# A change to a kernel

A Trainium2 kernel in Tile. Each change is traced through the code before it is run; then its result is given, and at the end why.

## The inputs

From the reference program:

~~~python
kernel_name = 'mk_adaln_d1_jaxref_r4_9a39cb'
~~~

The reference program's inputs, by name, type and shape:

~~~text
L0_attn_x: float32 [2, 1024, 1024]
L0_attn_wq: float32 [1024, 1024]
L0_attn_wk: float32 [1024, 1024]
L0_attn_wv: float32 [1024, 1024]
L0_attn_wo: float32 [1024, 1024]
L0_ffn_W_base: float32 [1024, 1024]
L0_ffn_b_base: float32 [1024]
L0_ffn_W_gate: float32 [8, 1024]
L0_ffn_W_thr: float32 [1024]
L0_ffn_b_thr: float32 [1]
L0_ffn_A_w: float32 [8, 16, 1024]
L0_ffn_B_w: float32 [8, 1024, 16]
L0_c: float32 [2, 1024]
L0_wmod: float32 [1024, 6144]
~~~

## The kernel

This version passes the check below. Parts that the changes do not touch are left out, as marked.

~~~python
import math
from contextlib import ExitStack
import concourse.bass as bass
import concourse.tile as tile
from concourse import mybir
from concourse.masks import make_identity
from concourse._compat import with_exitstack
F32 = mybir.dt.float32
F32R = mybir.dt.float32r
BF16 = mybir.dt.bfloat16
AF = mybir.ActivationFunctionType
ALU = mybir.AluOpType
AX = mybir.AxisListType
PSUM = mybir.MemoryType.PSUM if hasattr(mybir, "MemoryType") else bass.MemoryType.PSUM
DRAM = bass.MemoryType.DRAM
P = 128
D = 1024
NB = 2
S = 1024
KB = 8
NG = 8
CH = 512
SCALE = 1.0 / math.sqrt(32.0)
# ... lines 24 to 30 stand in the diff
    ctx: ExitStack,
    tc: tile.TileContext,
    x: bass.AP,
    wqkv: bass.AP,
    wo: bass.AP,
    wf: bass.AP,
    wfz: bass.AP,
    bw: bass.AP,
    cT: bass.AP,
    wmod: bass.AP,
    bbase: bass.AP,
    bthr: bass.AP,
    ropec: bass.AP,
    ropes: bass.AP,
    out: bass.AP,
):
    nc = tc.nc
    PE, ACT, DVE, POOL = nc.tensor, nc.scalar, nc.vector, nc.gpsimd
    dma = nc.sync.dma_start
    cp = ctx.enter_context(tc.tile_pool(name="cp", bufs=1))
    dr = ctx.enter_context(tc.tile_pool(name="dr", bufs=1, space=DRAM))
    ps = ctx.enter_context(tc.tile_pool(name="ps", bufs=1, space=PSUM))
    ACT.preload_act_table_set("natural_log_exp_and_others")
# ... lines 54 to 111 stand in the diff
            out=maskb[:, S - P :], in_=maskb[:, S - P :], pattern=[[-1, P]],
            compare_op=ALU.is_ge, fill=NEG, base=0, channel_multiplier=1,
        )
        maskt = ap.tile([P, P], BF16, name="maskt")
        POOL.memset(maskt, 0.0)
        POOL.affine_select(
            out=maskt, in_=maskt, pattern=[[1, P]],
            compare_op=ALU.is_ge, fill=NEG, base=0, channel_multiplier=-1,
        )
        rc = ap.tile([P, S], F32, name="rc")
        rs = ap.tile([P, S], F32, name="rs")
        KSt = [
            [ap.tile([98, 4, CH], F32R, name=f"ks_{i}_{c}") for c in range(2)] for i in range(2)
        ]
# ... lines 126 to 220 stand in the diff
                for wi, xi in ((0, 0), (0, 1), (1, 0)):
                    yield
                    PE.matmul(
# ... lines 224 to 245 stand in the diff
                parts = (hi, hi, lo)
            else:
                dst = KSt[n % 2][c]
                parts = (hi, lo, hi)
            for j, s in enumerate(parts):
                for h in range(4):
                    dma(
# ... lines 253 to 258 stand in the diff
            ls = ap.tile([P, 16], F32, name=f"ls_{n}_{c}", tag="ls", bufs=2)
            for i in range(4):
                keys = (4 * c + i + 1) * P
                for h in range(4):
                    yield
                    s1 = ps.tile([P, S], F32, name=f"s1_{n}_{c}_{i}_{h}", tag="s1", bufs=2)
                    for kc in range(c + 1):
                        lim = min(CH, keys - kc * CH)
                        wd = max(lim, 256)
                        PE.matmul(
                            s1[:, kc * CH : kc * CH + wd],
                            q[0:96, h, i * P : (i + 1) * P],
                            KSt[n % 2][kc][0:96, h, 0:wd],
                            start=True, stop=True,
                        )
                    col = h * 4 + i
                    DVE.tensor_tensor_reduce(
                        out=s1[:, 0:keys], in0=s1[:, 0:keys], in1=maskb[:, S - keys :],
# ... lines 277 to 307 stand in the diff
            pv = ps.tile([P, CH], F32, name=f"pv_{n}_{c}", tag="pv")
            nk = 4 * c + 4
            def values(kb, pt, q0):
                for h in range(4):
                    PE.matmul(
                        pv[32 * h : 32 * h + 32, q0:],
                        V[n, kb // 4][:, kb % 4, 32 * h : 32 * h + 32],
# ... lines 315 to 334 stand in the diff
                        KSt[n % 2][kb // 4][:, h, (kb % 4) * P : (kb % 4 + 1) * P],
                        q[:, h, m0:], start=True, stop=True,
                    )
# ... lines 338 to 361 stand in the diff
            return gen
        def step(gen, k):
# ... lines 364 to 406 stand in the diff
        bt = fp.tile([P, 1], F32, name="bt")
        dma(bt, bthr)
        wz_cols = ((0, NF, 0), (NF, NF, 1), (2 * NF, 256, 2))
        st = {}
        def wo_block(t):
            b, tb = t // 8, t % 8
            c, o = tb // 4, (tb % 4) * P
            if tb == 0:
# ... lines 415 to 421 stand in the diff
            for j in range(2):
                y = ps.tile([P, CH], F32, name=f"y_{t}_{j}", tag="s2", bufs=2)
                i = 0
                for kb in range(KB):
                    for wi, xi in ((0, 0), (1, 0), (0, 1)):
                        PE.matmul(
                            y, at[:, xi, kb, :], wo_t[j][:, wi, kb, :],
                            start=(i == 0), stop=(i == 23),
                        )
                        i += 1
                yg = fp.tile([P, CH], F32, name=f"yg_{t}_{j}", tag="yg", bufs=2)
                sl = slice(j * CH, (j + 1) * CH)
                DVE.tensor_tensor(yg, y, st["ga", b][:, sl], ALU.mult)
                POOL.tensor_tensor(xt[:, sl], xt[:, sl], yg, ALU.add)
            st["x1", t] = xt
            xn = fp.tile([P, D], F32, name=f"xn_{t}", tag="ot", bufs=2)
            layernorm(fp, xn, xt, f"f{t}")
# ... lines 439 to 449 stand in the diff
            hT = st["hT", t]
            z = ps.tile([P, CH], F32, name=f"z_{t}", tag="pv")
            xy = ps.tile([P, 2, CH], F32, name=f"xy_{t}", tag="s1", bufs=2)
            accs = [xy[:, 0], xy[:, 1], z]
            def main(acc, wt, width):
                i = 0
                for kb in range(KB):
                    for wi, xi in ((0, 0), (1, 0), (0, 1)):
                        PE.matmul(
                            acc[:, 0:width], hT[:, xi, kb, :], wt[:, wi, kb, :],
                            start=(i == 0), stop=False, skip_group_check=True,
                        )
                        i += 1
            main(z, wz_t, ZC)
            hg = fp.tile([P, 138], F32, name=f"hg_{t}", tag="hg", bufs=2)
            ACT.copy(hg, z[:, 256:ZC])
            sm = fp.tile([P, 8], F32, name=f"sm_{t}", tag="sm", bufs=2)
            gt = fp.tile([P, 8], F32, name=f"gt_{t}", tag="gt", bufs=2)
            lgt = hg[:, 128:136]
            DVE.tensor_reduce(out=sm[:, 0:1], in_=lgt, axis=AX.X, op=ALU.max, negate=True)
            ACT.activation(gt, lgt, AF.Exp, bias=sm[:, 0:1], accum_out=sm[:, 1:2])
            DVE.tensor_tensor(sm[:, 2:3], hg[:, 136:137], bt, ALU.add)
            ACT.activation(sm[:, 3:4], sm[:, 2:3], AF.Exp, scale=-1.0)
            DVE.tensor_scalar(sm[:, 3:4], sm[:, 3:4], 1.0, None, ALU.add)
            DVE.reciprocal(sm[:, 3:4], sm[:, 3:4])
            DVE.tensor_scalar(sm[:, 3:4], sm[:, 3:4], 0.125, None, ALU.mult)
            DVE.reciprocal(sm[:, 1:2], sm[:, 1:2])
            DVE.tensor_scalar(gt, gt, sm[:, 1:2], sm[:, 3:4], ALU.mult, ALU.subtract)
            DVE.tensor_scalar(gt, gt, 0.0, None, ALU.max)
            DVE.tensor_reduce(out=sm[:, 4:5], in_=gt, axis=AX.X, op=ALU.add)
            DVE.tensor_scalar(sm[:, 5:6], sm[:, 4:5], 0.0, None, ALU.is_equal)
            DVE.tensor_tensor(sm[:, 4:5], sm[:, 4:5], sm[:, 5:6], ALU.add)
            DVE.reciprocal(sm[:, 4:5], sm[:, 4:5])
            DVE.tensor_scalar(gt, gt, sm[:, 4:5], 2.0, ALU.mult, ALU.mult)
            hw = fp.tile([P, 8, 16], F32, name=f"hw_{t}", tag="hw", bufs=2)
            DVE.tensor_tensor(
                hw, hg[:, 0:128].rearrange("p (e r) -> p e r", e=8),
                gt.rearrange("p (e o) -> p e o", o=1).broadcast_to([P, 8, 16]), ALU.mult,
            )
            main(accs[0], wf_t[0], NF)
            main(accs[1], wf_t[1], NF)
            st["hw", t] = (hw, accs)
        def moe_block(t):
            b, tb = t // 8, t % 8
            hw, accs = st["hw", t]
            pt = ps.tile([P, P], F32, name=f"hp_{t}", tag="pj")
            PE.transpose(pt, hw.rearrange("p e r -> p (e r)"), ident)
            ht = fp.tile([P, 2, P], F32R, name=f"ht_{t}", tag="ht", bufs=2)
            DVE.tensor_copy(ht[:, 0, :], pt)
            DVE.tensor_tensor(ht[:, 1, :], pt, ht[:, 0, :].bitcast(F32), ALU.subtract)
            ot = fp.tile([P, D], F32, name=f"ot_{t}", tag="ot", bufs=2)
            for off, width, a in wz_cols:
                for i, (wi, xi) in enumerate(((0, 0), (1, 0), (0, 1))):
                    PE.matmul(
                        accs[a][:, 0:width], ht[:, xi, :], bw_h[:, wi, off : off + width],
                        start=False, stop=(i == 2), skip_group_check=True,
                    )
                sl = slice(off, off + width)
                DVE.tensor_tensor(ot[:, sl], accs[a][:, 0:width], bb[:, sl], ALU.add)
                POOL.tensor_tensor(ot[:, sl], ot[:, sl], st["gb", b][:, sl], ALU.mult)
                POOL.tensor_tensor(ot[:, sl], ot[:, sl], st["x1", t][:, sl], ALU.add)
            dma(out[b, tb * P : (tb + 1) * P, :], ot)
        NT = 16
        wo_block(0)
        tr_block(0)
        for t in range(NT):
            if t + 1 < NT:
                wo_block(t + 1)
            ffn_block(t)
            if t + 1 < NT:
                tr_block(t + 1)
            moe_block(t)
def _layout(inp):
    import numpy as np
    f = lambda n: np.asarray(inp["L0_" + n])
    ac = np.ascontiguousarray
    wqkv = np.stack([f("attn_" + n) for n in ("wq", "wk", "wv")])
    wqkv = wqkv.reshape(3, KB, P, NG, P).transpose(0, 3, 2, 1, 4)
    wo = f("attn_wo").reshape(KB, P, 2, CH).transpose(2, 1, 0, 3)
    wbT = f("ffn_W_base").T
    aT = f("ffn_A_w").reshape(P, D).T
    rest = np.concatenate(
        [
            wbT[:, 2 * NF :], aT, f("ffn_W_gate").T, f("ffn_W_thr")[:, None],
            np.zeros((D, 1), np.float32),
# ... lines 535 to 537 left out
    wf = wbT[:, : 2 * NF].reshape(KB, P, 2, NF).transpose(2, 1, 0, 3)
    wfz = rest.reshape(KB, P, ZC).transpose(1, 0, 2)
    bw = f("ffn_B_w").transpose(0, 2, 1).reshape(P, D)
    cT = f("c").reshape(NB, KB, P).transpose(2, 1, 0)
# ... lines 542 to 546 left out
    ropec = np.tile(cos, (4, 1)).astype(np.float32)
    ropes = np.tile(sin, (4, 1)).astype(np.float32)
    arrs = [
        f("attn_x"), wqkv, wo, wf, wfz, bw, cT, f("wmod"),
        np.broadcast_to(f("ffn_b_base"), (P, D)),
        np.broadcast_to(f("ffn_b_thr"), (P, 1)), ropec, ropes,
    ]
    return [ac(a) for a in arrs]
def kernel(**inputs):
# ... lines 556 to 560 left out
    for i, a in enumerate(_layout(inputs)):
        arrays[f"in_{i}_dram"] = a
        args.append(
            nc.dram_tensor(f"in_{i}_dram", a.shape, mybir.dt.from_np(a.dtype), kind="ExternalInput").ap()
        )
    args.append(nc.dram_tensor("out_0_dram", (NB, S, D), F32, kind="ExternalOutput").ap())
# ... lines 567 to 570 left out
~~~

## The check

Each version is built for the chip and then run in the instruction-level simulator with its race detector on. The run must end, and the outputs must be finite and agree with the reference within bounds. A version can fail by a data race, a semaphore race, a deadlock, NaN or inf, wrong values, a read of memory that it has not written, or a refusal by the build. The simulator fills memory that was never written with NaN and refuses most reads of bytes that still belong to an earlier tile. Tile gives a tile its slot at its first write; tiles of one tag take their slots in the order in which the code first writes them, while other ready work may be reordered; a deadlock over slots is found when the kernel is built.

## Change 1, to the kernel above

~~~diff
--- before.py
+++ after.py
@@ -24,7 +24,7 @@
 EPS = 1e-5
 NEG = -1e30
 ZC = 394
-DEL, LT, VT, PVT, FT = 6, 2, 1, 0, 15
+DEL, FO, RT = 7, 3, 3
 NF = 384
 @with_exitstack
 def adaln_block_kernel(
@@ -54,58 +54,131 @@
     ident = cp.tile([P, P], F32, name="ident")
     make_identity(nc, ident)
     modc = cp.tile([P, 4, KB, NB], F32, name="modc")
+    cst = cp.tile([P, KB, 32], F32, name="cst")
     aT_d = dr.tile([NB, 2, P, 2, NG, CH], F32, name="aT_d")
+    xs_d = dr.tile([2, P, 2, KB, CH], F32, name="xs_d")
     g_d = dr.tile([4, D], F32, name="g_d")
-    def split_rows(dst_hi, dst_lo, src, eng_hi, eng_lo):
-        if eng_hi is ACT:
-            ACT.copy(dst_hi, src)
-        else:
-            eng_hi.tensor_copy(dst_hi, src)
-        eng_lo.tensor_tensor(dst_lo, src, dst_hi.bitcast(F32), ALU.subtract)
-    def rstd_of(pool, mv, tag):
-        v = pool.tile([P, 1], F32, name="v_" + tag, tag="st_v", bufs=2)
-        DVE.tensor_scalar(v, mv[:, 1:2], EPS, None, ALU.add)
-        y = pool.tile([P, 1], F32, name="y_" + tag, tag="st_y", bufs=2)
-        ACT.activation(y, v, AF.Ln)
-        ACT.activation(y, y, AF.Exp, scale=-0.5)
-        t = pool.tile([P, 1], F32, name="t_" + tag, tag="st_t", bufs=2)
-        for _ in range(2):
-            DVE.tensor_tensor(t, y, y, ALU.mult)
-            DVE.tensor_tensor(t, t, v, ALU.mult)
-            DVE.tensor_scalar(t, t, -0.5, 1.5, ALU.mult, ALU.add)
-            DVE.tensor_tensor(y, y, t, ALU.mult)
-        return y
-    def layernorm(pool, dst, src, tag):
+    def split(dst_hi, dst_lo, src, lo_eng):
+        DVE.tensor_copy(dst_hi, src)
+        lo_eng.tensor_tensor(dst_lo, src, dst_hi.bitcast(F32), ALU.subtract)
+    def ln_stats(pool, src, tag):
         st = pool.tile([P, 2, 6], F32, name="bst_" + tag, tag="st_b", bufs=2)
         for j in range(2):
             DVE.bn_stats(st[:, j, :], src[:, j * CH : (j + 1) * CH])
-        mv = pool.tile([P, 2], F32, name="mv_" + tag, tag="st_m", bufs=2)
-        DVE.bn_aggr(mv, st)
-        r = rstd_of(pool, mv, tag)
-        DVE.tensor_scalar(dst, src, mv[:, 0:1], r, ALU.subtract, ALU.mult)
-    def ln_transposed(pool, src, sa, ca, b, dst, tag, tags, ftag, fbufs, lo_eng):
-        for j in range(2):
-            pt = ps.tile([P, 4, P], F32, name=f"tr_{tag}_{j}", tag=tags[j % len(tags)])
-            for i in range(4):
-                kb = 4 * j + i
-                PE.transpose(pt[:, i, :], src[:, kb * P : (kb + 1) * P], ident)
-            full = pool.tile([P, 4, P], F32, name=f"fu_{tag}_{j}", tag=ftag, bufs=fbufs)
-            for i in range(4):
-                kb = 4 * j + i
-                if i % 2 == 0:
-                    ACT.activation(
-                        full[:, i, :], pt[:, i, :], AF.Identity,
-                        bias=modc[:, sa, kb, b : b + 1], scale=modc[:, ca, kb, b : b + 1],
-                    )
-                else:
-                    DVE.tensor_scalar(
-                        full[:, i, :], pt[:, i, :],
-                        modc[:, ca, kb, b : b + 1], modc[:, sa, kb, b : b + 1],
-                        ALU.mult, ALU.add,
-                    )
-            split_rows(dst(0, 4 * j), dst(1, 4 * j), full, DVE, lo_eng)
+        mv = pool.tile([P, 4], F32, name="mv_" + tag, tag="st_m", bufs=2)
+        DVE.bn_aggr(mv[:, 0:2], st)
+        DVE.tensor_scalar(mv[:, 1:2], mv[:, 1:2], EPS, None, ALU.add)
+        return mv
+    def ln_root(mv):
+        ACT.activation(mv[:, 2:3], mv[:, 1:2], AF.Ln)
+        ACT.activation(mv[:, 2:3], mv[:, 2:3], AF.Exp, scale=-0.5)
+    def ln_apply(mv, dst, src):
+        y, t = mv[:, 2:3], mv[:, 3:4]
+        DVE.scalar_tensor_tensor(t, y, mv[:, 1:2], y, ALU.mult, ALU.mult)
+        DVE.tensor_scalar(t, t, -0.5, 1.5, ALU.mult, ALU.add)
+        DVE.tensor_tensor(y, y, t, ALU.mult)
+        DVE.tensor_scalar(dst, src, mv[:, 0:1], y, ALU.subtract, ALU.mult)
+    def layernorm(pool, dst, src, tag):
+        mv = ln_stats(pool, src, tag)
+        ln_root(mv)
+        ln_apply(mv, dst, src)
+    def modulate(dst, src, sa, ca, kb, b, eng):
+        if eng is ACT:
+            ACT.activation(
+                dst, src, AF.Identity,
+                bias=modc[:, sa, kb, b : b + 1], scale=modc[:, ca, kb, b : b + 1],
+            )
+        else:
+            eng.tensor_scalar(
+                dst, src, modc[:, ca, kb, b : b + 1], modc[:, sa, kb, b : b + 1],
+                ALU.mult, ALU.add,
+            )
+    def transposes(name, src, j, tag, bufs=1):
+        pt = ps.tile([P, 4, P], F32, name=name, tag=tag, bufs=bufs)
+        for i in range(4):
+            k0 = (4 * j + i) * P
+            PE.transpose(pt[:, i, :], src[:, k0 : k0 + P], ident)
+        return pt
+    def mod_unit(pm, kb, wm):
+        for j in range(4):
+            PE.matmul(
+                pm[32 * j : 32 * j + 32, :], cst[:, kb, :], wm[:, j * CH : (j + 1) * CH],
+                start=(kb == 0), stop=(kb == KB - 1), tile_position=(0, 32 * j),
+            )
+    def mod_columns(mr, half, which, plus, tag, bufs):
+        pt = transposes(f"mt_{which}", mr, 0, tag, bufs)
+        for jj in range(2):
+            j = 2 * half + jj
+            DVE.tensor_scalar(
+                modc[:, which, 4 * jj : 4 * jj + 4, :], pt[:, :, 32 * j : 32 * j + NB],
+                plus, None, ALU.add,
+            )
+    def mod_gates(pool, tag, mr, half, row):
+        a = pool.tile([P, CH], F32, name=f"ga_{row}", tag=tag, bufs=2)
+        s = pool.tile([P, CH], F32, name=f"gs_{row}", tag=tag, bufs=2)
+        DVE.tensor_scalar(s, mr, 0.0, 2.0, ALU.is_ge, ALU.mult)
+        DVE.tensor_scalar(s, s, 1.0, None, ALU.subtract)
+        DVE.tensor_tensor(a, mr, s, ALU.mult)
+        DVE.tensor_scalar(a, a, 0.25, None, ALU.max)
+        DVE.tensor_tensor(a, a, s, ALU.mult)
+        for jj in range(2):
+            j = 2 * half + jj
+            dma(g_d[row : row + NB, jj * CH : (jj + 1) * CH], a[32 * j : 32 * j + NB, :])
+    def wm_load(pool, gr, kb, tag, bufs):
+        wm = pool.tile([P, 2048], F32, name=f"wm_{gr}_{kb}", tag=tag, bufs=bufs)
+        dma(wm, wmod[kb * P : (kb + 1) * P, gr * 2048 : (gr + 1) * 2048])
+        return wm
+    ra = ctx.enter_context(tc.tile_pool(name="ra", bufs=1, side="right"))
+    xT = {}
+    def x_tiles(b, c):
+        xT[b, c] = ra.tile([P, 2, KB, CH], F32R, name=f"xT_{b}_{c}", tag=f"xT{c}")
+    with ExitStack() as pctx:
+        pp = pctx.enter_context(tc.tile_pool(name="pp", bufs=1))
+        c_sb = pp.tile([P, KB, NB], F32, name="c_sb")
+        dma(c_sb, cT)
+        xts = [pp.tile([P, D], F32, name=f"x_0_{tb}", tag="xp", bufs=4) for tb in range(8)]
+        for tb in range(4):
+            dma(xts[tb], x[0, tb * P : (tb + 1) * P, :])
+        wms = [wm_load(pp, 0, kb, "wm", 4) for kb in range(KB)]
+        for tb in range(4, 8):
+            dma(xts[tb], x[0, tb * P : (tb + 1) * P, :])
+        e_sb = pp.tile([P, KB, NB], F32, name="e_sb")
+        ACT.activation(e_sb, c_sb, AF.Exp, scale=-1.0)
+        DVE.tensor_scalar(e_sb, e_sb, 1.0, None, ALU.add)
+        DVE.reciprocal(e_sb, e_sb)
+        DVE.memset(cst, 0.0)
+        DVE.tensor_tensor(cst[:, :, 0:NB], c_sb, e_sb, ALU.mult)
+        xn = [pp.tile([P, KB, CH], F32, name=f"xnT_{c}") for c in range(2)]
+        def normalise(c):
+            for tb in range(4 * c, 4 * c + 4):
+                layernorm(pp, xts[tb], xts[tb], f"0_{tb}")
+                o = (tb % 4) * P
+                for j in range(2):
+                    pt = transposes(f"tr_0_{tb}_{j}", xts[tb], j, "s1", 2)
+                    dst = xn[c][:, 4 * j : 4 * j + 4, o : o + P]
+                    if j == 0:
+                        ACT.copy(dst, pt)
+                    else:
+                        DVE.tensor_copy(dst, pt)
+        def apply_mod(c):
+            x_tiles(0, c)
+            for kb in range(KB):
+                modulate(xn[c][:, kb, :], xn[c][:, kb, :], 0, 1, kb, 0, DVE if kb % 2 else ACT)
+                split(xT[0, c][:, 0, kb, :], xT[0, c][:, 1, kb, :], xn[c][:, kb, :],
+                      POOL if kb % 3 == 2 else DVE)
+        normalise(0)
+        pm = ps.tile([P, CH], F32, name="pm_0", tag="pv")
+        for kb in range(KB):
+            mod_unit(pm, kb, wms[kb])
+        mr = pp.tile([P, CH], F32, name="mr_0")
+        DVE.tensor_copy(mr, pm)
+        mod_columns(mr, 1, 1, 1.0, "s2", 2)
+        mod_columns(mr, 0, 0, 0.0, "s2", 2)
+        apply_mod(0)
+        normalise(1)
+        apply_mod(1)
     with ExitStack() as actx:
-        ap = actx.enter_context(tc.tile_pool(name="ap", bufs=1))
+        ap = actx.enter_context(tc.tile_pool(name="ap", bufs=1, reuse_waits="tile"))
         maskb = ap.tile([P, S], BF16, name="maskb")
         POOL.memset(maskb, 0.0)
         POOL.affine_select(
@@ -126,95 +199,28 @@
         for i in range(2):
             for c in range(2):
                 POOL.memset(KSt[i][c][96:98].bitcast(F32), 1.0)
-        c_sb = ap.tile([P, KB, NB], F32, name="c_sb")
-        dma(c_sb, cT)
-        e_sb = ap.tile([P, KB, NB], F32, name="e_sb")
-        ACT.activation(e_sb, c_sb, AF.Exp, scale=-1.0)
-        DVE.tensor_scalar(e_sb, e_sb, 1.0, None, ALU.add)
-        DVE.reciprocal(e_sb, e_sb)
-        cst = ap.tile([P, KB, 32], F32, name="cst")
-        DVE.memset(cst, 0.0)
-        DVE.tensor_tensor(cst[:, :, 0:NB], c_sb, e_sb, ALU.mult)
-        def mod_group(gr):
-            pm = ps.tile([P, CH], F32, name=f"pm_{gr}", tag="pv")
-            for kb in range(KB):
-                wm = ap.tile([P, 2048], F32, name=f"wm_{gr}_{kb}", tag="pt", bufs=2)
-                dma(wm, wmod[kb * P : (kb + 1) * P, gr * 2048 : (gr + 1) * 2048])
-                for j in range(4):
-                    PE.matmul(
-                        pm[32 * j : 32 * j + 32, :], cst[:, kb, :], wm[:, j * CH : (j + 1) * CH],
-                        start=(kb == 0), stop=(kb == KB - 1), tile_position=(0, 32 * j),
-                    )
-            mr = ap.tile([P, CH], F32, name=f"mr_{gr}", tag="t1", bufs=2)
-            DVE.tensor_copy(mr, pm)
-            def columns(half, which, plus):
-                pt = ps.tile([P, 4, P], F32, name=f"mt_{gr}_{which}", tag="s2", bufs=2)
-                for t in range(4):
-                    PE.transpose(pt[:, t, :], mr[:, t * P : (t + 1) * P], ident)
-                for jj in range(2):
-                    j = 2 * half + jj
-                    DVE.tensor_scalar(
-                        modc[:, which, 4 * jj : 4 * jj + 4, :], pt[:, :, 32 * j : 32 * j + NB],
-                        plus, None, ALU.add,
-                    )
-            def gates(half, row):
-                a = ap.tile([P, CH], F32, name=f"ga_{gr}", tag="t2", bufs=2)
-                s = ap.tile([P, CH], F32, name=f"gs_{gr}", tag="t2", bufs=2)
-                DVE.tensor_scalar(s, mr, 0.0, 2.0, ALU.is_ge, ALU.mult)
-                DVE.tensor_scalar(s, s, 1.0, None, ALU.subtract)
-                DVE.tensor_tensor(a, mr, s, ALU.mult)
-                DVE.tensor_scalar(a, a, 0.25, None, ALU.max)
-                DVE.tensor_tensor(a, a, s, ALU.mult)
-                for jj in range(2):
-                    j = 2 * half + jj
-                    dma(
-                        g_d[row : row + NB, jj * CH : (jj + 1) * CH], a[32 * j : 32 * j + NB, :]
-                    )
-            if gr == 0:
-                columns(0, 0, 0.0)
-                columns(1, 1, 1.0)
-            elif gr == 1:
-                gates(0, 0)
-                columns(1, 2, 0.0)
-            else:
-                columns(0, 3, 1.0)
-                gates(1, 2)
-        xT = {}
-        def load_batch(b):
-            for c in range(2):
-                xT[b, c] = ap.tile([P, 2, KB, CH], F32R, name=f"xT_{b}_{c}", tag=f"xT{c}")
-            for tb in range(8):
-                xt = ap.tile([P, D], F32, name=f"x_{b}_{tb}", tag="wraw", bufs=2)
-                dma(xt, x[b, tb * P : (tb + 1) * P, :])
-                layernorm(ap, xt, xt, f"{b}_{tb}")
-                c, o = tb // 4, (tb % 4) * P
-                ln_transposed(
-                    ap, xt, 0, 1, b,
-                    lambda hl, k0: xT[b, c][:, hl, k0 : k0 + 4, o : o + P],
-                    f"{b}_{tb}", ["pj", "pj"], "t1", 2, POOL,
-                )
-        def load_w(n, w):
-            g = n % NG
-            raw = ap.tile([P, KB, P], F32, name=f"wr_{n}_{w}", tag="wraw", bufs=2)
-            dma(raw, wqkv[w, g])
-            wt = ap.tile([P, 2, KB, P], F32R, name=f"w_{n}_{w}", tag="w", bufs=3)
-            split_rows(wt[:, 0], wt[:, 1], raw, ACT, POOL)
-            return wt
-        QS, V, W = {}, {}, {}
-        later = []
-        def v_transpose(n, c, vt):
-            pt = ps.tile([P, 4, P], F32, name=f"vp_{n}_{c}", tag="s2", bufs=2)
-            for t in range(4):
-                PE.transpose(pt[:, t, :], vt[:, t * P : (t + 1) * P], ident)
-            V[n, c] = ap.tile([P, 4, P], F32, name=f"v_{n}_{c}", tag="v", bufs=4)
-            DVE.tensor_copy(V[n, c], pt)
+        NS = NB * NG
+        QS, V, W, RAW = {}, {}, {}, {}
         SWAP = [i ^ 1 for i in range(32)]
+        acts = {}
+        now = [0, 0]
+        def at(dt, pos, fn):
+            acts.setdefault((now[0] + dt, pos), []).append(fn)
+        def run(pos):
+            now[1] = pos
+            q = acts.get((now[0], pos), [])
+            while q:
+                q.pop(0)()
+        def fetch_w(n, w):
+            RAW[n, w] = ra.tile([P, KB, P], F32, name=f"wr_{n}_{w}", tag="wraw", bufs=2)
+            dma(RAW[n, w], wqkv[w, n % NG])
+        def split_w(n, w):
+            wt = ra.tile([P, 2, KB, P], F32R, name=f"w_{n}_{w}", tag="w", bufs=3)
+            split(wt[:, 0], wt[:, 1], RAW[n, w], POOL)
+            W[n, w] = wt
         def proj(n, w, c):
             b = n // NG
-            if (n, w) not in W:
-                W[n, w] = load_w(n, w)
-            wt = W[n, w]
-            xt = xT[b, c]
+            wt, xt = W[n, w], xT[b, c]
             pj = ps.tile([P, CH], F32, name=f"pj_{n}_{w}_{c}", tag="pj")
             i = 0
             for kb in range(KB):
@@ -224,22 +230,24 @@
                         pj, wt[:, wi, kb, :], xt[:, xi, kb, :], start=(i == 0), stop=(i == 23)
                     )
                     i += 1
+            at(1, 0, lambda: evac(n, w, c, pj))
+        def evac(n, w, c, pj):
+            t1 = ap.tile([P, CH], F32, name=f"t1_{n}_{w}_{c}", tag="t1", bufs=2)
+            ACT.copy(t1, pj)
             if w == 2:
-                vt = ap.tile([P, CH], F32, name=f"vt_{n}_{c}", tag="t1", bufs=2)
-                ACT.copy(vt, pj)
-                later.append((VT, lambda: v_transpose(n, c, vt)))
+                at(1, 4, lambda: v_transpose(n, c, t1))
                 return
             sl = slice(c * CH, (c + 1) * CH)
-            t1 = ap.tile([P, CH], F32, name=f"t1_{n}_{w}_{c}", tag="t1", bufs=2)
             t2 = ap.tile([P, CH], F32, name=f"t2_{n}_{w}_{c}", tag="t2", bufs=2)
             DVE.stream_shuffle(t2, pj, SWAP)
-            ACT.copy(t1, pj)
+            POOL.tensor_tensor(t2, t2, rs[:, sl], ALU.mult)
             POOL.tensor_tensor(t1, t1, rc[:, sl], ALU.mult)
-            POOL.tensor_tensor(t2, t2, rs[:, sl], ALU.mult)
             POOL.tensor_tensor(t1, t1, t2, ALU.add)
+            at(RT, 3, lambda: stack(n, w, c, t1))
+        def stack(n, w, c, t1):
             hi = ap.tile([P, CH], F32R, name=f"hi_{n}_{w}_{c}", tag="hi", bufs=2)
             lo = ap.tile([P, CH], F32R, name=f"lo_{n}_{w}_{c}", tag="lo", bufs=2)
-            split_rows(hi, lo, t1, ACT, DVE)
+            split(hi, lo, t1, DVE)
             if w == 0:
                 dst = ap.tile([98, 4, CH], F32R, name=f"qs_{n}_{c}", tag="qs", bufs=3)
                 QS[n, c] = dst
@@ -253,6 +261,12 @@
                         dst[32 * j : 32 * j + 32, h, :].bitcast(F32),
                         s[32 * h : 32 * h + 32, :].bitcast(F32),
                     )
+        def v_transpose(n, c, vt):
+            pt = transposes(f"vp_{n}_{c}", vt, 0, "s2", 2)
+            def copy():
+                V[n, c] = ap.tile([P, 4, P], F32, name=f"v_{n}_{c}", tag="v", bufs=4)
+                DVE.tensor_copy(V[n, c], pt)
+            at(1, 3, copy)
         def pass1(n, c):
             q = QS[n, c]
             nm = ap.tile([P, 16], F32, name=f"nm_{n}_{c}", tag="nm", bufs=2)
@@ -277,31 +291,39 @@
                         scale=-SCALE, scalar=3e38, op0=ALU.add, op1=ALU.min,
                         accum_out=nm[:, col : col + 1],
                     )
-                    ACT.activation(
-                        s1[:, 0:keys], s1[:, 0:keys], AF.Exp, bias=nm[:, col : col + 1],
-                        scale=-1.0, accum_out=ls[:, col : col + 1],
-                    )
-            later.append((LT, lambda: row_sums(n, c, q, nm, ls)))
-        def row_sums(n, c, q, nm, ls):
+                    def expo(s1=s1, keys=keys, col=col):
+                        ACT.activation(
+                            s1[:, 0:keys], s1[:, 0:keys], AF.Exp, bias=nm[:, col : col + 1],
+                            scale=-1.0, accum_out=ls[:, col : col + 1],
+                        )
+                    at(1, 2, expo)
             lg = ap.tile([P, 16], F32, name=f"lg_{n}_{c}", tag="lg", bufs=2)
             ex = ap.tile([P, 16], F32, name=f"ex_{n}_{c}", tag="ex", bufs=2)
-            ACT.activation(lg, ls, AF.Ln)
-            ACT.activation(ex, lg, AF.Exp, scale=-1.0)
-            DVE.tensor_tensor(ex, ex, ls, ALU.mult)
-            DVE.scalar_tensor_tensor(lg, ex, -1.0, lg, ALU.add, ALU.add)
-            DVE.tensor_tensor(nm, nm, lg, ALU.subtract)
-            DVE.tensor_scalar(nm, nm, 1.0 / SCALE, None, ALU.mult)
-            pt = ps.tile([16, P], F32, name=f"lt_{n}_{c}", tag="s2", bufs=2)
-            PE.transpose(pt, nm, ident)
-            lr = ap.tile([16, 2, P], F32R, name=f"lr_{n}_{c}", tag="lr", bufs=2)
-            DVE.tensor_copy(lr[:, 0, :], pt)
-            DVE.tensor_tensor(lr[:, 1, :], pt, lr[:, 0, :].bitcast(F32), ALU.subtract)
-            ld = dr.tile([2, 16, P], F32, name=f"ld_{n}_{c}", tag="ld", bufs=2)
-            dma(ld.rearrange("s a q -> a s q"), lr.bitcast(F32))
-            dma(
-                q[96:98].rearrange("s h t -> s (h t)").bitcast(F32),
-                ld.rearrange("s a q -> s (a q)"),
-            )
+            def logs():
+                ACT.activation(lg, ls, AF.Ln)
+                ACT.activation(ex, lg, AF.Exp, scale=-1.0)
+                DVE.tensor_scalar(nm, nm, 1.0 / SCALE, None, ALU.mult)
+            def combine():
+                DVE.tensor_tensor(ex, ex, ls, ALU.mult)
+                DVE.scalar_tensor_tensor(lg, ex, -1.0, lg, ALU.add, ALU.add)
+                DVE.scalar_tensor_tensor(nm, lg, -1.0 / SCALE, nm, ALU.mult, ALU.add)
+            def rows():
+                pt = ps.tile([16, P], F32, name=f"lt_{n}_{c}", tag="s2", bufs=2)
+                PE.transpose(pt, nm, ident)
+                lr = ap.tile([16, 2, P], F32R, name=f"lr_{n}_{c}", tag="lr", bufs=2)
+                def store():
+                    DVE.tensor_copy(lr[:, 0, :], pt)
+                    DVE.tensor_tensor(lr[:, 1, :], pt, lr[:, 0, :].bitcast(F32), ALU.subtract)
+                    ld = dr.tile([2, 16, P], F32, name=f"ld_{n}_{c}", tag="ld", bufs=2)
+                    dma(ld.rearrange("s a q -> a s q"), lr.bitcast(F32))
+                    dma(
+                        q[96:98].rearrange("s h t -> s (h t)").bitcast(F32),
+                        ld.rearrange("s a q -> s (a q)"),
+                    )
+                at(1, 3, store)
+            at(1, 3, logs)
+            at(2, 3, combine)
+            at(3, 4, rows)
         def pass2(n, c):
             b, g = n // NG, n % NG
             q = QS[n, c]
@@ -315,20 +337,23 @@
                         pt[:, h, q0:],
                         start=(kb == 0), stop=(kb == nk - 1), tile_position=(0, 32 * h),
                     )
-                if kb < nk - 1:
-                    return
+                if kb == nk - 1:
+                    at(1, 3, store)
+            def store():
                 hi = ap.tile([P, CH], F32R, name=f"ah_{n}_{c}", tag="hi", bufs=2)
                 lo = ap.tile([P, CH], F32R, name=f"al_{n}_{c}", tag="lo", bufs=2)
-                DVE.tensor_copy(hi, pv)
+                ACT.copy(hi, pv)
                 DVE.tensor_tensor(lo, pv, hi.bitcast(F32), ALU.subtract)
                 dma(aT_d[b, c, :, 0, g, :], hi.bitcast(F32))
                 dma(aT_d[b, c, :, 1, g, :], lo.bitcast(F32))
             for kb in range(nk):
                 q0 = max(0, kb - 4 * c) * P
                 m0 = min(q0, 256)
-                pt = ap.tile([P, 4, CH], F32, name=f"pt_{n}_{c}_{kb}", tag="pt", bufs=2)
+                pt = None
                 for h in range(4):
                     yield
+                    if h == 0:
+                        pt = ap.tile([P, 4, CH], F32, name=f"pt_{n}_{c}_{kb}", tag="pt", bufs=2)
                     s2 = ps.tile([P, CH], F32, name=f"s2_{n}_{c}_{kb}_{h}", tag="s2", bufs=2)
                     PE.matmul(
                         s2[:, m0:],
@@ -338,24 +363,58 @@
                     if kb >= 4 * c:
                         DVE.tensor_tensor(s2[:, q0 : q0 + P], s2[:, q0 : q0 + P], maskt, ALU.add)
                     ACT.activation(pt[:, h, q0:], s2[:, q0:], AF.Exp, scale=SCALE)
-                later.append((PVT, lambda kb=kb, pt=pt, q0=q0: values(kb, pt, q0)))
-        def run_all(gen):
-            for _ in gen:
-                pass
-        mod_group(0)
-        dma(rc, ropec)
-        dma(rs, ropes)
-        load_batch(0)
-        mod_group(1)
-        mod_group(2)
-        NS = NB * NG
+                at(1, 4, lambda kb=kb, pt=pt, q0=q0: values(kb, pt, q0))
+        def prep(tb):
+            xt = ra.tile([P, D], F32, name=f"x_1_{tb}", tag="wraw", bufs=2)
+            dma(xt, x[1, tb * P : (tb + 1) * P, :])
+            box = {}
+            def stats():
+                box["mv"] = ln_stats(ap, xt, f"1_{tb}")
+            def half(j):
+                pt = transposes(f"tr_1_{tb}_{j}", xt, j, "s2", 2)
+                def take():
+                    full = ap.tile([P, 4, P], F32, name=f"fu_{tb}_{j}", tag="t1", bufs=2)
+                    for i in range(4):
+                        modulate(full[:, i, :], pt[:, i, :], 0, 1, 4 * j + i, 1, DVE if i % 2 else ACT)
+                    hi = ap.tile([P, 4, P], F32R, name=f"xh_{tb}_{j}", tag="hi", bufs=2)
+                    lo = ap.tile([P, 4, P], F32R, name=f"xl_{tb}_{j}", tag="lo", bufs=2)
+                    split(hi, lo, full, POOL)
+                    c, o = tb // 4, (tb % 4) * P
+                    for s, v in ((0, hi), (1, lo)):
+                        dma(xs_d[c, :, s, 4 * j : 4 * j + 4, o : o + P], v.bitcast(F32))
+                at(1, 3, take)
+            at(3, 3, stats)
+            at(4, 3, lambda: ln_root(box["mv"]))
+            at(5, 3, lambda: ln_apply(box["mv"], xt, xt))
+            at(6, 4, lambda: half(0))
+            at(8, 4, lambda: half(1))
+        def reload(c):
+            x_tiles(1, c)
+            for s in range(2):
+                dma(xT[1, c][:, s].bitcast(F32), xs_d[c, :, s])
+        def mod_late(gr, pool, tag, bufs, ptag, gate, col):
+            pm = ps.tile([P, CH], F32, name=f"pm_{gr}", tag=ptag)
+            box = {}
+            def unit(kb):
+                if kb == 0:
+                    for k in range(bufs):
+                        box[k] = wm_load(pool, gr, k, tag, bufs)
+                mod_unit(pm, kb, box[kb])
+                if kb + bufs < KB:
+                    box[kb + bufs] = wm_load(pool, gr, kb + bufs, tag, bufs)
+                if kb == KB - 1:
+                    at(1, 3, rows)
+            def rows():
+                mr = ap.tile([P, CH], F32, name=f"mr_{gr}", tag="t1", bufs=2)
+                ACT.copy(mr, pm)
+                mod_gates(ap, "t2", mr, *gate)
+                at(1, 4, lambda: mod_columns(mr, *col, "s2", 2))
+            return unit
         def filler(s):
             n, c = s // 2 + 1, s % 2
             if n >= NS or n < 0:
                 return
-            if c == 0 and n % NG == 0:
-                load_batch(n // NG)
-            for w, cc in (((0, 0), (1, 0), (1, 1)), ((2, 0), (0, 1), (2, 1)))[c]:
+            for w, cc in (((0, 0), (1, 0), (2, 0)), ((1, 1), (0, 1), (2, 1)))[c]:
                 yield from proj(n, w, cc)
         def primed(gen):
             next(gen, None)
@@ -364,43 +423,76 @@
             for _ in range(k):
                 if next(gen, "end") == "end":
                     return
-        run_all(filler(-2))
-        second = []
-        with tc.manual_schedule(engines={mybir.EngineType.PE}):
-            for tick in range(-16, 32 * NS + DEL + 40):
+        FILL = [5, 5, 5, 5, 4, 5, 5, 5, 5, 4, 4, 4, 4, 4, 4, 4]
+        T0 = -32 - FO
+        now[0] = T0
+        dma(rc, ropec)
+        dma(rs, ropes)
+        for w in (0, 1):
+            fetch_w(0, w)
+            split_w(0, w)
+        at(2, 3, lambda: (fetch_w(0, 2), split_w(0, 2)))
+        g1 = mod_late(1, ap, "pt", 2, "pv", (0, 0), (1, 2, 0.0))
+        for kb in range(KB):
+            at(10 + 3 * kb, 4, lambda kb=kb: g1(kb))
+        for n in range(1, NS):
+            base = 32 * (n - 2) + 16 - FO - T0
+            at(base + 2, 3, lambda n=n: fetch_w(n, 1))
+            at(base + 6, 3, lambda n=n: (split_w(n, 1), fetch_w(n, 0)))
+            at(base + 12, 3, lambda n=n: (split_w(n, 0), fetch_w(n, 2)))
+            at(base + 18, 3, lambda n=n: split_w(n, 2))
+        for tb in range(8):
+            at(22 * tb + 6 - T0, 3, lambda tb=tb: prep(tb))
+        at(32 * (NG - 2) + 17 - FO - T0, 3, lambda: reload(0))
+        at(32 * (NG - 1) + 1 - FO - T0, 3, lambda: reload(1))
+        first = fill = second = iter(())
+        rate = 1
+        ENG = {mybir.EngineType.PE, mybir.EngineType.Activation, mybir.EngineType.DVE}
+        with tc.manual_schedule(engines=ENG):
+            for tick in range(T0, 32 * NS + DEL + 4):
+                now[0] = tick
                 s, u = tick // 16, tick % 16
                 if u == 0:
-                    fill = primed(filler(s))
-                    first = primed(pass1((s + 1) // 2, (s + 1) % 2)) if s + 1 < 2 * NS else iter(())
-                    fdone = 0
-                if tick - DEL >= 0 and (tick - DEL) % 16 == 0 and (tick - DEL) // 16 < 2 * NS:
+                    s1_ = s + 1
+                    first = primed(pass1(s1_ // 2, s1_ % 2)) if 0 <= s1_ < 2 * NS else iter(())
+                if (tick + FO) % 16 == 0:
+                    fill = primed(filler((tick + FO) // 16))
+                if tick >= DEL and (tick - DEL) % 16 == 0 and (tick - DEL) // 16 < 2 * NS:
                     q = (tick - DEL) // 16
-                    second.append((primed(pass2(q // 2, q % 2)), 1 + q % 2))
+                    second = primed(pass2(q // 2, q % 2))
+                    rate = 1 + q % 2
+                run(0)
+                step(second, rate)
+                run(2)
+                run(3)
+                run(4)
                 step(first, 1)
-                for gen, r in second[-1:]:
-                    step(gen, r)
-                due = [a for t, a in later if t <= 0]
-                later[:] = [(t - 1, a) for t, a in later if t > 0]
-                want = min(72, -(-72 * (u + 1) // FT))
-                half = (want - fdone) // 2
-                step(fill, half)
-                for a in due:
-                    a()
-                step(fill, want - fdone - half)
-                fdone = want
+                step(fill, FILL[(tick + FO) % 16])
+                run(6)
+        assert not any(acts.values()), [k for k, v in acts.items() if v]
     with ExitStack() as fctx:
         fp = fctx.enter_context(tc.tile_pool(name="fp", bufs=1))
-        def load_split(name, src, shape):
-            t = fp.tile([P, 2, *shape], F32R, name=name)
+        pm = ps.tile([P, CH], F32, name="pm_2", tag="pj")
+        for kb in range(KB):
+            mod_unit(pm, kb, wm_load(ra, 2, kb, "w", 3))
+        mr = fp.tile([P, CH], F32, name="mr_2", tag="yg", bufs=2)
+        ACT.copy(mr, pm)
+        mod_columns(mr, 0, 3, 1.0, "s2", 2)
+        mod_gates(fp, "ot", mr, 1, 2)
+        def load_split(name, src, shape, pool, tag, bufs=1):
+            t = pool.tile([P, 2, *shape], F32R, name=name, tag=tag, bufs=bufs)
             for kb in range(shape[0]):
-                raw = fp.tile([P, shape[1]], F32, name=f"r_{name}_{kb}", tag="raw", bufs=3)
+                raw = ra.tile([P, shape[1]], F32, name=f"r_{name}_{kb}", tag="wraw", bufs=2)
                 dma(raw, src[:, kb, :])
-                split_rows(t[:, 0, kb, :], t[:, 1, kb, :], raw, ACT, DVE)
+                hi = t[:, 0, kb, :]
+                ACT.copy(hi, raw)
+                eng = POOL if kb % 3 == 2 else DVE
+                eng.tensor_tensor(t[:, 1, kb, :], raw, hi.bitcast(F32), ALU.subtract)
             return t
-        wo_t = [load_split(f"wo{j}", wo[j], [KB, CH]) for j in range(2)]
-        wz_t = load_split("wz", wfz, [KB, ZC])
-        wf_t = [load_split(f"wf{j}", wf[j], [KB, NF]) for j in range(2)]
-        bw_t = load_split("bw", bw.rearrange("p (o n) -> p o n", o=2), [2, CH])
+        wo_t = [load_split(f"wo{j}", wo[j], [KB, CH], ra, f"xT{j}") for j in range(2)]
+        wz_t = load_split("wz", wfz, [KB, ZC], fp, "wz")
+        wf_t = [load_split(f"wf{j}", wf[j], [KB, NF], fp, f"wf{j}") for j in range(2)]
+        bw_t = load_split("bw", bw.rearrange("p (o n) -> p o n", o=2), [2, CH], ra, "w", 3)
         bw_h = bw_t.rearrange("p s o n -> p s (o n)")
         bb = fp.tile([P, D], F32, name="bb")
         dma(bb, bbase)
@@ -415,7 +507,7 @@
                 for row, nm_ in ((b, "ga"), (2 + b, "gb")):
                     st[nm_, b] = fp.tile([P, D], F32, name=f"{nm_}_{b}", tag=nm_)
                     dma(st[nm_, b], g_d[row : row + 1, :].partition_broadcast(P))
-            at = fp.tile([P, 2, NG, P], F32R, name=f"at_{t}", tag="at", bufs=1)
+            at = ra.tile([P, 2, NG, P], F32R, name=f"at_{t}", tag="w", bufs=3)
             dma(at.bitcast(F32), aT_d[b, c, :, :, :, o : o + P])
             xt = fp.tile([P, D], F32, name=f"xt_{t}", tag="xt", bufs=2)
             dma(xt, x[b, tb * P : (tb + 1) * P, :])
@@ -439,11 +531,13 @@
             st["xn", t] = xn
         def tr_block(t):
             b = t // 8
-            hT = fp.tile([P, 2, KB, P], F32R, name=f"hT_{t}", tag="hT", bufs=1)
-            ln_transposed(
-                fp, st["xn", t], 2, 3, b, lambda hl, k0: hT[:, hl, k0 : k0 + 4, :],
-                f"f{t}", ["pj", "pj"], "yg", 2, DVE,
-            )
+            hT = ra.tile([P, 2, KB, P], F32R, name=f"hT_{t}", tag="w", bufs=3)
+            for j in range(2):
+                pt = transposes(f"tr_f{t}_{j}", st["xn", t], j, "pj")
+                full = fp.tile([P, 4, P], F32, name=f"fu_f{t}_{j}", tag="yg", bufs=2)
+                for i in range(4):
+                    modulate(full[:, i, :], pt[:, i, :], 2, 3, 4 * j + i, b, DVE if i % 2 else ACT)
+                split(hT[:, 0, 4 * j : 4 * j + 4, :], hT[:, 1, 4 * j : 4 * j + 4, :], full, DVE)
             st["hT", t] = hT
         def ffn_block(t):
             b, tb = t // 8, t % 8
~~~

### Trace

1. Hunks in order.
- Constants: `DEL, FO, RT = 7, 3, 3`.
- Prologue: `cst` moves to `cp`; new DRAM `xs_d`; one Newton step in `ln_apply`; new pools `ra` (right side) and `pp` (among its tags `xp`, `wm`, `xnT_0`, `xnT_1`); PSUM tags `s1`, `s2`, `pv`.
- `ap` gains `reuse_waits="tile"`.
- A tick scheduler `at`/`run`; weights move to `ra` tags `wraw` (2) and `w` (3).
- `proj` defers `evac`; `DVE.stream_shuffle(t2, pj, SWAP)` now follows `ACT.copy(t1, pj)`.
- `stack`, `v_transpose`, `expo`, `logs`, `combine`, `rows` and `store` are deferred.
- `prep` and `reload` stage batch 1 through `xs_d`; `mod_late` runs group 1.
- The manual schedule covers PE, ACT and DVE.
- FFN: `mod_unit` for group 2; `wo_t` on tags `xT0`/`xT1`; `bw_t`, `at` and `hT` on tag `w`.

2. Timeline. T0 = -35. `filler(s)` starts at tick 16s-3. `FILL` sums to 5+5+5+5+4+5+5+5+5+7×4 = 72 = 3 × 24 matmuls. Cumulative counts reach 24 at index 4, 48 within index 9 and 72 at index 15. After priming, step k runs matmul k and continues to the next yield, so `at(1, 0, evac)` is queued at indices 4, 9 and 15. At index 9 the count goes 44→48, exactly 48. Each evac therefore runs at pos 0 before the next proj's first write to the single `pj` slot.

3. Does `W[n, w]` exist when needed? `primed(filler(-2))` at -35 reads `W[0,0]`, already split. At index 4 (-31) `W[0,1]` is read, and at -26 `W[0,2]`, which was split at -33. For n≥1, with B = 32(n-2)+13: `split_w(n,1)` at B+6, `(n,0)` at B+12, `(n,2)` at B+18. Head n starts at 32(n-1)-3 = B+16 with w=0, reads `W[n,1]` at B+20 and `W[n,2]` at B+25. All are present.

4. Are `w` slots free in time? The three slots hold head n-1. Its c=1 filler starts at 32(n-2)+13 = B with order (1,1),(0,1),(2,1), whose last matmuls fall at B+4, B+9 and B+15. The splits at B+6, B+12, B+18 each follow the matching release. A free slot exists for every DVE write.

5. `wraw` (2 slots) with `prep`. A prep tile lives from t0 = 22tb+6 to t0+8. RAW lifetimes are B+2..B+6, B+6..B+12 and B+12..B+18, and each split precedes the next fetch, so one RAW is live at a time. Preps are 22 ticks apart, so the peak is two tiles.

6. `s1` (2 slots): one score tile per tick. `expo` runs at pos 2 of the next tick, before `step(first, 1)` allocates another. The final step of `pass1` at u=15 queues `expo` at pos 2 and `logs` at pos 3 of the following tick, so `ls` is complete before `Ln`. `combine` gives nm/SCALE - lg/SCALE, equal to the old (nm - lg)/SCALE.

7. Do Q and K exist for `pass1`? `pass1(n,0)` is primed at 32n-16; head n c=0 starts at F = 32n-35. Q evac at F+5, stack F+8; K chunk 0 evac F+10, stack F+13 = 32n-22. `pass1(n,1)` at 32n needs K chunk 1 (stack 32n-11) and Q chunk 1 (32n-6). K chunk 0 of head n overwrites the `KSt[n%2]` of head n-2, whose `pass2(n-2,1)` runs 32n-41..32n-26, before 32n-22. Row offsets for q=(n,0): `rows` at 32n+2, `store` at 32n+3; `pass2` starts at 32n+7.

8. `qs` (3 slots): Q(n,0) is written at 32n-27 and read until 32n+22; Q(n,1) lives 32n-6..32n+38. At 32n-27 the live tiles are (n-1,0) until 32n-10 and (n-1,1), written 32n-38; (n-2,1) has its last steps at 32n-26. That is a fourth tile for one tick. The writer is a sync-queue DMA. The two remaining steps of `pass2(n-2,1)` need only PE and ACT/DVE and data loaded long before, so the DMA waits one tick and proceeds. No cycle closes through it.

9. `s2` (2 slots). `pass2` tiles are consumed inside their own step. Held tiles are written at pos 4 and read at pos 3 of the next tick, so one free slot must remain for `pass2`. Modulo 32: `rows` at 2 and 18. `v_transpose` for c=0: evac F+16, transpose F+17 = 32n-18 ≡ 14; for c=1 ≡ 30. `half` at 22tb+12 and 22tb+14: 12,14; 34,36; 56,58; 78,80; 100,102; 122,124; 144,146; 166,168. Modulo 16 these are 12,14; 2,4; and so on, and both 14 and 2 collide.

10. Tick 14: `half(1)` of prep 0 and `v_transpose(1,0)` both run at pos 4 (32-18 = 14). Each writes an `s2` tile, and both slots are held. Tick 15: `step(second, rate)` comes before `run(3)`. `pass2(0,0)` was primed at tick 7 with rate 1 and has 16 steps, ticks 7..22, so it is active. Step 9 (kb=2, h=0) writes a new `s2` tile by `PE.matmul`, which needs a slot.

11. What frees a slot? `take` (`modulate` on DVE and ACT) or `copy` (`DVE.tensor_copy(V[n, c], pt)`), both written at pos 3 of tick 15. On DVE the step's own `DVE.tensor_tensor(s2[...], s2[...], maskt, ALU.add)` (kb=2 ≥ 0) is written first, and on ACT its `Exp` is written first. With `manual_schedule(engines=ENG)` holding these engines to written order, and the Trainium skill's page "PSUM — Partial Sum Buffer" stating that the ScalarE and VectorE queues are strict FIFO, the cycle closes. The matmul waits for a slot, the slot waits for `copy` or `take`, those wait behind the mask add, and the mask add waits for the matmul. The PSUM budget is pj 1 + pv 1 + s1 4 + s2 2 = 8 banks, and the tag has `bufs=2`. Tick 34 repeats the pattern: `half(0)` of prep 1 and `rows` together, with `pass2(0,1)` running 23..38 and its ACT `Exp` ahead of `take`, though `store` on DVE has no mask add ahead there (kb<4 is false at kb=6, so the add is present).

12. Earlier ticks: `mod_late` units run at -25..-4, `rows` at -3, `mod_columns` at -2 together with `v_transpose(0,1)`. No `pass2` is active there and `mod_columns` is consumed at once, so this closes. `pv` is released at -3, before the first `values` at 11.

13. Remaining places. `reload(0)` at 206 follows the last read of `xT[0,0]` (head 7, c=0 filler 189..204) and the prep 3 stores. FFN tag `w`: `bw_t` stays, while `at` and `hT` alternate over two slots; `at(t+1)` is released before `hT(t+1)` and `hT(t)` after `ffn_block(t)`, which fits. SBUF: `ra` is 64+8+24 = 96 KiB; `ap` is about 2+8+32+4+4+4+4+24+8+16 = 106 KiB plus small tiles, about 205 KiB with `cp`. That is near the 208 KiB limit, but the old kernel held the same tags in `ap`, so growth is small. `pp` is 16+32+32+2 = 82 KiB beside `ra`.

14. Weighing. The `s2` slot cycle at ticks 14–15 is fixed by written order and arises on every schedule; a deadlock over slots is found at build. A space refusal is only possible. The forecast is a deadlock.

Verdict before the run: it deadlocks (chance of passing: 7 in 100).

### Result

The version deadlocked.

~~~text
DeadlockException: Deadlock detected!
Tile wr_2_2_1406 (needed by I-1407, InstDMACopy from kernel.py::216) is waiting for a slot of tag 'wraw' of pool 'ra' (bufs=2); all of that tag's slots are held by wr_2_0_1274, wr_2_1_1178.
Tile s2_0_0_2_0_1173 (needed by I-1174, InstMatmult from kernel.py::358) is waiting for a slot of tag 's2' of pool 'ps' (bufs=2); all of that tag's slots are held by tr_1_0_1_1153, vp_1_0_1158.
If the tiles on a line above must be live at the same time, raise bufs= for their tag or give some of them another tag.
  line 661, in kernel: with tile.TileContext(nc) as tc:
~~~

## Trying a fix

Steps 9 to 11 found it: tr_1_0_1 and vp_1_0 hold both s2 slots, so s2_0_0_2_0 waits. The wraw line follows, as wr_2_1 awaits its split on stalled DVE. Prep must avoid residues 2 and 14; an odd base also clears tb 1, 3 and 6.

~~~diff
--- before.py
+++ after.py
@@ -443,5 +443,5 @@
             at(base + 18, 3, lambda n=n: split_w(n, 2))
         for tb in range(8):
-            at(22 * tb + 6 - T0, 3, lambda tb=tb: prep(tb))
+            at(22 * tb + 7 - T0, 3, lambda tb=tb: prep(tb))
         at(32 * (NG - 2) + 17 - FO - T0, 3, lambda: reload(0))
         at(32 * (NG - 1) + 1 - FO - T0, 3, lambda: reload(1))
~~~

Every half now falls on an odd tick, 22tb+13 or 22tb+15, while v_transpose and rows keep even ones, so pass2 always finds one free s2 slot. The last take moves to 170, before reload(0) at 206, and wraw still peaks at two tiles. What remains is a fault that the early stop hid: the four-tile moment of qs, the FFN reuse of w, or values after one Newton step. Chance of passing: 77 in 100.

The patched version passed the check.

The run confirms the arithmetic: moving `prep` by one tick is enough, and the qs, FFN and value risks named in the forecast did not fail the check. The patched version was not run on a chip. The patch cures the fault and gives up only one tick of `prep`'s lead over `reload`. It rests on tick parity, which no line enforces, so a later shift of `rows` or `v_transpose` would need the same count.

## Why change 1 failed

The deciding rule comes from the code: `tc.manual_schedule(engines=ENG)` holds PE, ACT and DVE to written order, so a deferred reader cannot overtake an earlier instruction of its engine that depends on the write still waiting for the slot the reader would free. Before the change only PE was ordered by hand, and each transpose's readers were written directly after it.

On a chip. The build stops while the instructions are being ordered, so no program exists and nothing reaches a chip.

The trace in hindsight. The forecast was right, and steps 9 to 11 decided it, down to the tick and the two held tiles. Step 11's aside on tick 34 is wrong in one clause: "`store` on DVE has no mask add ahead there". `pass2(0,1)` starts at tick 23 with rate 2, so tick 35 begins kb=6, and 6 ≥ 4 puts the mask add ahead, as the aside's own bracket says. The build stopped before that second collision; the odd base in the patched version removes it too. Step 13's space sum was an estimate, and the passing run shows that the tiles fit.

To carry over. When a change holds the engine that reads a tile to written order and defers that read to a later tick, list the ticks on which deferred tiles of one tag coincide. Check that a slot stays free for the next instruction that takes one of that tag, or that the readers are written before it.
